# A change to a kernel

A Trainium2 kernel in raw Bass for eight cores. Each change is traced through the code before it is run; then its result is given, and at the end why.

## The inputs

From the reference program:

~~~python
kernel_name = 'mk_macaron_d1_jaxref_2048_098491'
def setup_inputs(seed: int = 0):
    np.random.seed(seed)
    _w = jnp.asarray
    def _L0_attn_setup():
        import jax, jax.numpy as jnp
        import numpy as np
        EMBED_DIM = 2048
        NUM_HEADS = 32
        HEAD_DIM = EMBED_DIM // NUM_HEADS
        BATCH = 2
        SEQ_LEN = 2048
        key = jax.random.key(seed)
        ks = jax.random.split(key, 5)
        scale = 1.0 / np.sqrt(EMBED_DIM)
        x = jax.random.normal(ks[0], (BATCH, SEQ_LEN, EMBED_DIM), dtype=jnp.float32)
        Wq = jax.random.normal(ks[1], (EMBED_DIM, EMBED_DIM), dtype=jnp.float32) * scale
        Wk = jax.random.normal(ks[2], (EMBED_DIM, EMBED_DIM), dtype=jnp.float32) * scale
        Wv = jax.random.normal(ks[3], (EMBED_DIM, EMBED_DIM), dtype=jnp.float32) * scale
        Wo = jax.random.normal(ks[4], (EMBED_DIM, EMBED_DIM), dtype=jnp.float32) * scale
        return {'x': x, 'Wq': Wq, 'Wk': Wk, 'Wv': Wv, 'Wo': Wo}
    _L0_attn_in = _L0_attn_setup()
    def _L0_ffn_setup():
        import jax, jax.numpy as jnp
        import numpy as np
        EPS = 1e-05
        NUM_BITS = 8
        def _round_ste(x):
            return x + jax.lax.stop_gradient(jnp.round(x) - x)
        def _clamp_ste(x, lo=-1.0, hi=1.0):
            return x + jax.lax.stop_gradient(jnp.clip(x, lo, hi) - x)
        def ternary_quantize(w):
            scale = jnp.maximum(jnp.mean(jnp.abs(w)), EPS)
            q = _clamp_ste(_round_ste(w / scale))
            return scale * q
        def quantized_relu2(x, num_bits=NUM_BITS, eps=EPS):
            x = jnp.square(jax.nn.relu(x))
            xmax = jnp.maximum(jnp.max(x, axis=-1, keepdims=True), eps)
            num_steps = 2 ** num_bits - 1
            return _round_ste(x / xmax * num_steps) / num_steps * xmax
        key = jax.random.key(seed)
        k1, k2, k3 = jax.random.split(key, 3)
        B, S, D = (4, 2048, 2048)
        H = 4 * D
        std = 0.5 * D ** (-0.5)
        x = jax.random.normal(k1, (B, S, D), dtype=jnp.float32)
        c_fc = jax.random.normal(k2, (D, H), dtype=jnp.float32) * std
        c_proj = jax.random.normal(k3, (D, H), dtype=jnp.float32) * std
        return {'x': x, 'c_fc': c_fc, 'c_proj': c_proj}
    _L0_ffn_in = _L0_ffn_setup()
    _d = {
        "L0_attn_x": _L0_attn_in["x"],
        "L0_attn_Wq": _L0_attn_in["Wq"],
        "L0_attn_Wk": _L0_attn_in["Wk"],
        "L0_attn_Wv": _L0_attn_in["Wv"],
        "L0_attn_Wo": _L0_attn_in["Wo"],
        "L0_ffn_c_fc": _L0_ffn_in["c_fc"],
        "L0_ffn_c_proj": _L0_ffn_in["c_proj"],
    }
    _x0 = _d["L0_attn_x"]
    _d["L0_attn_x"] = jax.random.normal(jax.random.fold_in(jax.random.key(seed), 1), (8, 2048, 2048), dtype=_x0.dtype)
    del _x0
    return _d
~~~

## The kernel

This version passes the check below. Parts that the changes do not touch are left out, as marked.

~~~python
import numpy as np
import concourse.bass as bass
import concourse.mybir as mybir
from concourse.bass_utils import run_bass_kernel_spmd
from concourse.alu_op_type import AluOpType as OP
F32 = mybir.dt.float32
BF16 = mybir.dt.bfloat16
FP16 = mybir.dt.float16
FP8 = mybir.dt.float8e4
AF = mybir.ActivationFunctionType
AX = mybir.AxisListType
S = 2048
D = 2048
H = 8192
LN_EPS = 1e-5
T_EPS = 1e-5
NELEM_W = float(D * H)
MAGIC = 12582912.0
RND = 8388608.0
# ... lines 20 to 31 stand in the diff
        self.first = tag == "A"
        def sem(name):
            return nc.alloc_semaphore(f"{tag}_{name}")
        self.v0 = 0 if self.first else 128
        self.u0 = 0 if self.first else 16
        self.h0 = 0 if self.first else 2
        if self.first:
            self.yT = [sem(f"yT{i}") for i in range(4)]
            self.ul = [sem(f"ul{i}") for i in range(2)]
            self.w1ld = [sem(f"w1ld{i}") for i in range(3)]
            self.xm_t = sem("xm_t")
            self.xm_rq = sem("xm_rq")
            self.xm_sq = sem("xm_sq")
            self.xm_d = sem("xm_d")
            self.xm_b = sem("xm_b")
            self.xm_ev = sem("xm_ev")
            self.z1 = sem("z1")
            self.z2 = sem("z2")
            self.z3 = sem("z3")
            self.ust = [sem(f"ust{i}") for i in range(3)]
            self.xl = [sem(f"xl{i}") for i in range(2)]
            self.xadd = sem("xadd")
            self.xst = [sem(f"xst{i}") for i in range(2)]
            self.mm1 = sem("mm1")
            self.relu = sem("relu")
            self.mx = sem("mx")
            self.mm2 = sem("mm2")
            self.ev2 = sem("ev2")
        else:
            self.yT, self.ul, self.w1ld = before.yT, before.ul, before.w1ld
            self.xm_t, self.xm_rq, self.xm_sq = before.xm_t, before.xm_rq, before.xm_sq
            self.xm_d, self.xm_b, self.xm_ev = before.xm_d, before.xm_b, before.xm_ev
            self.z1, self.z2, self.z3 = before.z1, before.z2, before.z3
        if self.first:
            self.wuld = [sem(f"wuld{i}") for i in range(6)]
            self.rx = [sem(f"rx{i}") for i in range(2)]
            self.vl = [sem(f"vl{i}") for i in range(3)]
        else:
            self.wuld, self.rx = before.wuld, before.rx
            self.vl = before.vl + [sem(f"vl{i}") for i in range(3, 7)]
        self.tT = sem("tT")
        self.wpe = sem("wpe")
        self.wsb = sem("wsb")
        self.wad = sem("wad")
        self.wrl = sem("wrl")
        self.wmx = sem("wmx")
        self.wust = [sem(f"wust{i}") for i in range(4)]
        self.sS = sem("sS")
        self.swd = sem("swd")
        self.swp = sem("swp")
        if not self.first:
            self.swst = [sem(f"swst{i}") for i in range(3)]
        self.vpe = sem("vpe")
        self.vsb = sem("vsb")
        self.vev = sem("vev")
        self.rst = [sem(f"rst{i}") for i in range(2)]
    def pairs1(self):
        return 16 if self.first else 32
    def blocks(self):
        return (2, 3) if self.first else (0, 1, 2, 3)
    def item0(self):
        return 64 if self.first else 0
    def bank1(self, role, n, xy):
        return 2 * ((role + (3 if self.first else 0) - n) % 4) + xy
    def bank2(self, role, m, xy):
        return 2 * ((role - m) % 4) + xy
    def w1slot(self, i):
        return (1, 0, 2)[i % 3] if self.first else i % 3
    def w1raw(self, i):
        return self.first or i < 16
    def w1count(self, i):
        before = 0 if self.first else (160, 192, 160)[self.w1slot(i)]
        return before + sum(32 if self.w1raw(k) else 16
                            for k in range(i + 1) if self.w1slot(k) == self.w1slot(i))
    def wulot(self, wi):
        return wi if wi < 2 else 2 + (wi - 2) % 4
    def wucount(self, wi):
        before = 0 if self.first else (16, 16, 224, 224, 208, 208)[self.wulot(wi)]
# ... lines 110 to 112 left out
        before = 0 if self.first or w % k > 2 else (608, 592, 592)[w % k]
# ... lines 114 to 128 left out
        return (0,) * 7
    return (2, 1, 1, 1, 2, 1, 1) if m % 2 == 0 else (2, 2, 2, 1, 0, 0, 0)
def yn_count(t):
    return t + 3 if t < 8 else (1, 2, 1, 2, 11, 12, 3, 4)[t - 8]
def g_tiles():
    items = []
    for cg in range(4):
        for i in range(4 * cg + 4):
            c0 = max(i * 128, cg * 512)
            items.append(("main", cg, i, c0, (cg + 1) * 512 - c0, "D" if i >= 4 * cg else "A"))
        done = [cg - 1] if cg else []
        for g in done + ([3] if cg == 3 else []):
            for j in range(4 * g, 4 * g + 4):
                for b in range(0, j, 4):
                    w = min(4, j - b)
                    eng = "A" if len(items) % 2 else "D"
                    items.append(("mirror", g, j, b * 128, w * 128, eng))
    return items
def build_program():
    nc = bass.Bass("TRN2", target_bir_lowering=False)
    x_h = nc.dram_tensor("x", [S, D], F32, kind="ExternalInput").ap()
    cfc_h = nc.dram_tensor("cfc", [16, 128, 8192], F32, kind="ExternalInput").ap()
    cpj_h = nc.dram_tensor("cpj", [16, 128, 8192], F32, kind="ExternalInput").ap()
    watt_h = nc.dram_tensor("watt", [16, 128, 8192], F32, kind="ExternalInput").ap()
    id_h = nc.dram_tensor("identin", [128, 128], F32, kind="ExternalInput").ap()
    out_h = nc.dram_tensor("out", [S, D], F32, kind="ExternalOutput").ap()
    w1d = nc.dram_tensor("w1d", [16, 128, 16384], FP8).ap()
    w2d = nc.dram_tensor("w2d", [28, 128, 8192], FP8).ap()
    u_d = nc.dram_tensor("u_d", [64, 128, 1024], FP16).ap()
    uw_d = nc.dram_tensor("uw_d", [4, 32, 128, 1024], FP16).ap()
    x1d = nc.dram_tensor("x1d", [S, D], F32).ap()
    x2d = nc.dram_tensor("x2d", [S, D], F32).ap()
    yd = nc.dram_tensor("yd", [S, D], FP16).ap()
    base = 17408
    def at(name, shape, dtype, off):
        return nc.alloc_sbuf_tensor_at(name, shape, dtype, offset=base + off)
    identf = at("identf", [128, 128], F32, 0)
    offm = at("offm", [128, 128], F32, 512)
    onesf = at("onesf", [128, 128], F32, 1024)
    identh = at("identh", [128, 128], FP16, 1536)
    vec = at("vec", [128, 256], F32, 1792)
    pmat = at("pmat", [128, 64], F32, 2816)
    bst = at("bst", [128, 8 * 24], F32, 3072)
    O_MB = 4 * KB
    O_Y0 = 12 * KB
    O_Y1 = 44 * KB
    O_ACC = 76 * KB
    O_W = 140 * KB
    O_Q = 172 * KB
    O_US = 188 * KB
    O_UL = 194 * KB
    O_Z = 198 * KB
    V_SB, V_INV, V_EPSQ, V_C, V_NMAGIC, V_PMAGIC = 0, 2, 4, 5, 6, 7
    V_MX, V_M2, V_RQ, V_SQ, V_T, V_SC = 16, 32, 48, 64, 80, 96
    V_MV, V_VAR, V_STD, V_RS, V_NB, V_TT = 112, 128, 136, 144, 152, 160
    V_DG, V_NM, V_SUM, V_RSUM, V_PART = 168, 184, 200, 216, 232
    LATE = 92
    def col(c, n=1):
        return vec[:, c:c + n]
    mb = [at(f"mb{h}", [128, 1024], F32, O_MB + h * 4 * KB) for h in range(2)]
    yTA = [at(f"yTA{h}", [128, 16 * 1024], FP16, o) for h, o in enumerate((O_Y0, O_Y1))]
    aP = [at(f"aP{h}", [128, 16 * 1024], FP16, o) for h, o in enumerate((O_Y0, O_Y1))]
    acc = at("acc", [128, 8 * 2048], F32, O_ACC)
    xs = [at(f"xs{i}", [128, 2048], F32, O_ACC + i * 8 * KB) for i in range(4)]
    ys = [at(f"ys{i}", [128, 2048], FP16, O_ACC + (32 + 4 * i) * KB) for i in range(4)]
    wp = [at(f"wp{i}", [128, 2048], F32, O_W + i * 8 * KB) for i in range(4)]
    qs = [at(f"qs{i}", [128, 8192], FP8, O_Q + i * 8 * KB) for i in range(2)]
    us = [at(f"us{i}", [128, 1024], FP16, o)
          for i, o in enumerate((O_US, O_US + 2 * KB, O_US + 4 * KB, O_Q + 14 * KB))]
    ul = [at(f"ul{i}", [128, 1024], FP16, O_UL + i * 2 * KB) for i in range(2)]
    zz = [at(f"zz{i}", [128, 1024], F32, O_Z + i * 4 * KB) for i in range(2)]
    tT = [at(f"tT{i}", [128, 8 * 512], FP16, O_ACC + i * 8 * KB) for i in range(3)]
    w1 = [at(f"w1{i}", [128, 14336], FP8, o)
          for i, o in enumerate((O_Q, O_ACC + 24 * KB, O_ACC + 38 * KB))]
    keep = [at(f"keep{i}", [128, 2048], F32, O_Y1 + i * 8 * KB) for i in range(4)]
    junk = [at(f"junk{i}", [128, 2048], BF16, O_ACC + (56 + 4 * i) * KB) for i in range(2)]
# ... lines 205 to 210 stand in the diff
    t3x = at("t3x", [128, 4096], FP8, O_W + 16 * KB)
    sS = [at(f"sS{i}", [128, 16 * 256], FP16, o)
          for i, o in enumerate((O_W, O_Q, O_W + 16 * KB))]
    wu = [at(f"wu{i}", [128, 8192], FP8, o)
          for i, o in enumerate((O_W + 8 * KB, O_W + 24 * KB, O_ACC, O_ACC + 8 * KB,
                                 O_ACC + 16 * KB, O_ACC + 24 * KB))]
    acw = at("acw", [128, 4 * 2048], F32, O_ACC + 32 * KB)
    xr = [at(f"xr{i}", [128, 2048], F32, o) for i, o in enumerate((O_MB, O_Z))]
    vl = [at(f"vl{i}", [128, 1024], FP16, o)
          for i, o in enumerate((O_UL, O_UL + 2 * KB, O_US + 4 * KB, O_W + 8 * KB, O_W + 10 * KB,
                                 O_W + 12 * KB, O_W + 14 * KB))]
    yna = at("yna", [128, 8 * 2048], FP16, O_Y0)
# ... lines 223 to 229 stand in the diff
    def ynat(t):
        return yna[:, t * 2048:(t + 1) * 2048] if t < 8 else ynb[t - 8][:]
    G16 = at("G16", [128, 16 * 2048], FP16, O_ACC)
    Pm = [at(f"Pm{i}", [128, 8 * 2048], BF16, o) for i, o in enumerate((O_W, O_Y0))]
    wsm = at("wsm", [128, 16 * 2048], BF16, O_ACC)
    Mm = [at(f"Mm{i}", [128, 8 * 2048], BF16, o) for i, o in enumerate((O_W, O_Y0))]
    Nm = at("Nm", [128, 16 * 2048], BF16, O_ACC)
    wb = [at(f"wb{i}", [128, 8192], BF16, O_Y1 + i * 16 * KB) for i in range(2)]
    wst = [at(f"wst{i}", [128, 2048], F32, O_Q + i * 8 * KB) for i in range(2)]
    xt = [at(f"xt{i}", [128, 2048], F32, O_W + i * 8 * KB) for i in range(3)]
    y2 = [at(f"y2{i}", [128, 2048], FP16, O_W + (24 + 4 * i) * KB) for i in range(2)]
    yTt = [at(f"yTt{i}", [128, 2048], FP16, o)
           for i, o in enumerate((O_Z, O_Z + 4 * KB, O_US, O_US + 4 * KB))]
    ps = nc.alloc_psum_tensor("ps", [128, 4096], F32)
    def bank(b, n=512):
        return ps[:, b * 512:b * 512 + n]
    A = Ffn(nc, "A")
    Cc = Ffn(nc, "C", A)
# ... lines 248 to 254 stand in the diff
    s_qst = [sem(f"qst{i}") for i in range(2)]
    s_sign2 = sem("sign2")
    s_tq = sem("tq")
    s_t3 = sem("t3")
    s_q2st = [sem(f"q2st{i}") for i in range(3)]
    s_tst = [sem(f"tst{i}") for i in range(TQ)]
    s_xr = [sem(f"xr{i}") for i in range(2)]
    s_xs = [sem(f"xs{i}") for i in range(4)]
    s_lv = sem("lv")
    s_ls = sem("ls")
    s_lc = sem("lc")
    s_ynorm = sem("ynorm")
    s_turn = sem("turn")
    s_part = sem("part")
    s_tot = sem("tot")
    s_scale = sem("scale")
    s_yn = sem("yn")
    s_yv = sem("yv")
    s_yd = [sem(f"yd{i}") for i in range(2)]
    g_pe = sem("g_pe")
    g_evA = sem("g_evA")
    g_evD = sem("g_evD")
    s_wst = [sem(f"wst{i}") for i in range(2)]
    s_cva = sem("cva")
    s_wo = sem("wo")
    s_wv = sem("wv")
    p_pe = sem("p_pe")
    p_ev = sem("p_ev")
    sc_pe = sem("sc_pe")
    sc_mx = sem("sc_mx")
    sc_exp = sem("sc_exp")
    sc_rs = sem("sc_rs")
    m_pe = sem("m_pe")
    m_ev = sem("m_ev")
    n_pe = sem("n_pe")
    n_ev = sem("n_ev")
    s_yTt = [sem(f"yTt{i}") for i in range(4)]
    s_xt = [sem(f"xt{i}") for i in range(3)]
    s_x2 = [sem(f"x2{i}") for i in range(3)]
    o_pe = sem("o_pe")
    o_ev = sem("o_ev")
    s_y2 = sem("y2")
    GT = g_tiles()
    g_val = []
    counts = {"A": 0, "D": 0}
    g_after = {}
    for it in GT:
        counts[it[5]] += 1
        g_val.append(counts[it[5]])
        if it[0] == "main":
            g_after[it[1]] = dict(counts)
    g_total = dict(counts)
    def pe_mm1_slab(te, s):
        if s == 0:
            for i in range(4):
                te.wait_ge(A.yT[i], 32)
        for jl in range(4):
            for tb in range(2):
                n = s * 8 + jl * 2 + tb
                if n >= NBANK:
                    te.wait_ge(A.mx, n - NBANK + 1)
                for dc in range(16):
                    if jl % 2 == 0 and tb == 0 and dc % 8 == 0:
                        te.wait_ge(s_sign, 4 * s + jl + dc // 8 + 1)
                    o = ((1, 2), (0, 3))[jl // 2][dc // 8] * 2048 + (dc % 8) * 256 + (jl % 2) * 128
                    i = te.matmul(bank(n % NBANK), qs[s % 2][:, o:o + 128],
                                  yTA[0][:, dc * 1024 + tb * 512:dc * 1024 + (tb + 1) * 512],
                                  start=(dc == 0), stop=(dc == 15))
                i.then_inc(A.mm1, 1)
    def pe_w1_pair(te, F, h, i, n, mid):
        slab = w1[F.w1slot(i)]
        y = yTA[h]
        d0 = [y[:, c * 1024:(c + 1) * 1024] for c in range(16)]
        def moving(op, c):
            if op == 0:
                return d0[c][:, 0:512]
# ... lines 331 to 412 left out
    def pe_mm2_slab(te, kp, dp):
        i2 = kp * 4 + dp
        te.wait_ge(s_sign2, 8 * (i2 + 1))
        for tc in range(8):
# ... lines 417 to 419 left out
            elif n2 < 4:
                te.wait_ge(A.wad, 92)
            elif n2 < NBANK:
# ... lines 423 to 433 left out
    def pe_w2_pair(te, F, m, mid):
# ... lines 435 to 447 left out
        for k, (op, role, fresh) in enumerate(SLOTS):
            wi = m * 7 + k
            for xy in range(2):
                if xy == 0:
                    te.wait_ge(F.wuld[F.wulot(wi)], F.wucount(wi))
                if k == 0 and xy == 0:
# ... lines 454 to 457 left out
                    elif not F.first:
                        te.wait_ge(F.wad, 6 * (last - 1 + m) + 6)
                    elif m == 1:
                        te.wait_ge(A.ev2, 128)
                if k == 1:
                    if m >= 1:
                        te.wait_ge(F.vev, 14 * (m - 1) + 7 + xy)
                    elif not F.first:
# ... lines 466 to 474 left out
                if k == 3:
                    if m >= 1:
                        te.wait_ge(F.vev, 14 * (m - 1) + 13 + xy)
                    elif not F.first:
# ... lines 479 to 603 left out
                    te.wait_ge(p_ev, n - 7)
                for k in range(16):
                    i = te.matmul(bank(n % 8), G16[:, k * 2048 + dc * 128:k * 2048 + (dc + 1) * 128],
                                  wb[fq % 2][:, k * 512:(k + 1) * 512],
                                  start=(k == 0), stop=(k == 15))
                i.then_inc(p_pe, 1)
    def pe_scores(te):
        te.wait_ge(p_ev, 64)
        for ec in range(16):
            if ec % 4 == 0:
                te.wait_ge(s_cva, 16 + 4 * (ec // 4 + 1))
            if ec >= 2:
                te.wait_ge(sc_exp, ec - 1)
            wq = wb[(ec // 4) % 2]
            for ft in range(4):
                for dc in range(16):
                    i = te.matmul(bank((ec % 2) * 4 + ft),
                                  wq[:, dc * 512 + (ec % 4) * 128:dc * 512 + (ec % 4 + 1) * 128],
                                  Pm[dc // 8][:, (dc % 8) * 2048 + ft * 512:
                                              (dc % 8) * 2048 + (ft + 1) * 512],
                                  start=(dc == 0), stop=(dc == 15))
            i.then_inc(sc_pe, 1)
    def pe_m(te):
        te.wait_ge(sc_exp, 15)
        for gq in range(4):
            for fc in range(16):
                n = gq * 16 + fc
                if n == 4:
                    te.wait_ge(sc_exp, 16)
                if n >= 8:
                    te.wait_ge(m_ev, n - 7)
                for ec in range(16):
                    if fc == 0:
                        te.wait_ge(s_wo, gq * 16 + ec + 1)
                    if n == 0 and ec == 15:
                        te.wait_ge(sc_exp, 16)
                    i = te.matmul(bank(n % 8), wsm[:, ec * 2048 + fc * 128:ec * 2048 + (fc + 1) * 128],
                                  wb[gq % 2][:, ec * 512:(ec + 1) * 512],
                                  start=(ec == 0), stop=(ec == 15))
                i.then_inc(m_pe, 1)
    def pe_n(te):
        te.wait_ge(m_ev, 64)
        for dq in range(4):
            te.wait_ge(s_wv, 4 * (dq + 1))
            for dl in range(4):
                for gq in range(4):
                    n = (dq * 4 + dl) * 4 + gq
                    if n >= 8:
                        te.wait_ge(n_ev, n - 7)
                    for fc in range(16):
                        i = te.matmul(bank(n % 8),
                                      wb[dq % 2][:, fc * 512 + dl * 128:fc * 512 + (dl + 1) * 128],
                                      Mm[fc // 8][:, (fc % 8) * 2048 + gq * 512:
                                                  (fc % 8) * 2048 + (gq + 1) * 512],
                                      start=(fc == 0), stop=(fc == 15))
                    i.then_inc(n_pe, 1)
    def pe_o(te):
        te.wait_ge(n_ev, 64)
        for t in range(16):
            te.wait_ge(s_yTt[t % 4], 16 * (t // 4 + 1))
            for gq in range(4):
                n = t * 4 + gq
                if n >= 8:
                    te.wait_ge(o_ev, n - 7)
                for dc in range(16):
                    i = te.matmul(bank(n % 8), yTt[t % 4][:, dc * 128:(dc + 1) * 128],
                                  Nm[:, dc * 2048 + gq * 512:dc * 2048 + (gq + 1) * 512],
                                  start=(dc == 0), stop=(dc == 15))
                i.then_inc(o_pe, 1)
    def tensor_program(te):
        pe_ffn(te, A)
        pe_gram(te)
        pe_p(te)
        pe_scores(te)
        pe_m(te)
        pe_n(te)
# ... lines 680 to 689 stand in the diff
                se.wait_ge(s_wfree, k - 1)
        se.activation(out=out[:], in_=piece(k)[:], func=AF.Abs, bias=0.0, scale=1.0,
                      accum_out=pmat[:, p:p + 1]).then_inc(s_wfree, 1)
    def act_sign(se, k, u):
        s = u // 4
        done = 4 * s + ORD.index(u % 4) + 1
        se.wait_ge(s_r, done)
        if u % 4 == ORD[0] and s >= 2:
            se.wait_ge(A.mm1, 8 * (s - 1))
            se.wait_ge(s_qst[s % 2], 16 * (s // 2))
        i = se.activation(out=qs[s % 2][:, (u % 4) * 2048:(u % 4 + 1) * 2048], in_=piece(k)[:],
                          func=AF.Sign, bias=col(V_NMAGIC), scale=1.0, saturate=False)
        i.then_inc(s_sign, 1)
# ... lines 703 to 709 stand in the diff
                      bias=col(V_PMAGIC), scale=col(V_INV + 1)).then_inc(s_r, 1)
    def act_sign2(se, k):
        i2 = k // 8
        se.wait_ge(s_r, 64 + k + 1)
        if k % 8 == 0:
            if i2 == 0:
                se.wait_ge(A.wpe, 14 * 14)
            if i2 == 2:
                se.wait_ge(s_wfree, 192)
            if i2 >= 3:
                se.wait_ge(A.mm2, 8 * (i2 - 2))
                se.wait_ge(s_tq, 3 * ((i2 - 3) // 2 + 1))
                se.wait_ge(s_t3, (i2 - 3) // 2 + 1)
                se.wait_ge(s_q2st[i2 % 3], q2count(i2 - 3))
        if i2 == 1 and k % 8 == 6:
            se.wait_ge(A.wust[3], 16 * 16)
        se.activation(out=qs2[i2 % 3][:, (k % 8) * 1024:(k % 8 + 1) * 1024], in_=wp2[k % 4][:],
                      func=AF.Sign, bias=col(V_NMAGIC), scale=1.0,
                      saturate=False).then_inc(s_sign2, 1)
    def q2count(i2):
        return 16 * sum(2 - i % 2 for i in range(i2 % 3, i2 + 1, 3))
    def act_relu(se, n):
        w = n // 2
        if n % 2 == 0 and w >= 3:
            se.wait_ge(A.ust[w % 3], 16 * (w // 3))
        se.wait_ge(A.mm1, n + 1)
        se.activation(out=us[w % 3][:, (n % 2) * 512:(n % 2 + 1) * 512], in_=bank(n % NBANK),
                      func=AF.Relu, bias=0.0, scale=1.0).then_inc(A.relu, 1)
    def act_w1_copy(se, F, n, q):
        k = (0, 1, 2)[q // 2]
        xy = q % 2
        se.wait_ge(F.wpe, 14 * n + 2 * k + xy + 1)
        if n >= 1:
            se.wait_ge(F.wmx, 8 * (n - 1) + q + 1)
            se.wait_ge(F.wrl, 8 * (n - 1) + q + 1)
        elif not F.first and q == 0:
            se.wait_ge(o_pe, 64)
        role = (RA, RC, RA)[k]
        se.activation(out=sb1[q][:], in_=bank(F.bank1(role, n, xy)), func=AF.Copy, bias=0.0,
                      scale=1.0).then_inc(F.wsb, 1)
    def act_w1_relu(se, F, n, q):
        k, xy = q // 2, q % 2
        jl = xy + (0, 2, 0, 2)[k]
        half = (0, 1, 1, 0)[k]
        if k in (0, 1):
            if n >= 1:
                se.wait_ge(F.wust[jl], 16 * n)
            elif F.first and jl < 3:
                se.wait_ge(A.ust[jl], 16 * (22, 21, 21)[jl])
            elif F.first:
                se.wait_ge(s_qst[1], 128)
        if k < 3:
            se.wait_ge(F.wad, 6 * n + q + 1)
            src = sb1[(0, 1, 2, 3, 4, 5)[q]][:]
        else:
            se.wait_ge(F.wpe, 14 * n + 13 + xy)
            src = bank(F.bank1(RA, n, xy))
        se.activation(out=us[jl][:, half * 512:(half + 1) * 512], in_=src, func=AF.Relu,
                      bias=0.0, scale=1.0).then_inc(F.wrl, 1)
    def act_w2_copy(se, F, m, q):
        k = q // 2
        xy = q % 2
        se.wait_ge(F.vpe, 14 * m + 2 * k + xy + 1)
        if m >= 1:
            se.wait_ge(F.vev, 14 * (m - 1) + q + 1)
        elif q == 0:
            if F.first:
                se.wait_ge(s_q2st[1], q2count(13))
                se.wait_ge(s_tq, 21)
                se.wait_ge(s_t3, 7)
                for i in (0, 1, 3):
                    se.wait_ge(F.wust[i], 16 * 16)
            else:
                for i in range(4):
                    se.wait_ge(F.wust[i], 16 * 32)
        role = (RA, RC, RA)[k]
        se.activation(out=sb2[q][:], in_=bank(F.bank2(role, m, xy)), func=AF.Copy, bias=0.0,
                      scale=1.0).then_inc(F.vsb, 1)
    def act_square(se, F, v):
        se.wait_ge(F.z1, F.v0 + v + 1)
        se.activation(out=zz[v % 2][:], in_=zz[v % 2][:], func=AF.Square, bias=0.0,
                      scale=1.0).then_inc(F.z2, 1)
    def act_xmax_sqrt(se, F, h):
        se.wait_ge(F.xm_rq, F.h0 + h + 1)
        se.activation(out=col(V_SQ + h * 8, 8), in_=col(V_RQ + h * 8, 8), func=AF.Sqrt,
                      bias=0.0, scale=1.0).then_inc(F.xm_sq, 1)
# ... lines 796 to 798 left out
        se.activation(out=mb[h][:], in_=ps[:, lo * 512:lo * 512 + 1024], func=AF.Copy, bias=0.0,
                      scale=1.0).then_inc(F.xm_ev, 1)
# ... lines 801 to 803 left out
        se.activation(out=col(V_STD + half * 4, 4), in_=col(V_VAR + half * 4, 4), func=AF.Sqrt,
                      bias=0.0, scale=1.0).then_inc(s_ls, 1)
# ... lines 806 to 821 left out
        se.dma_start(out=xr[t % 2][:], in_=x1d[t * 128:(t + 1) * 128, :]).then_inc(s_xr[t % 2], 16)
# ... lines 823 to 827 left out
        se.activation(out=ynat(t), in_=xr[t % 2][:], func=AF.Identity, bias=col(V_NB + t),
                      scale=col(V_RS + t)).then_inc(s_yn, 1)
# ... lines 830 to 845 left out
    def act_ffn(se, F):
# ... lines 847 to 917 left out
        early = 0
        for m in range(pairs):
# ... lines 920 to 922 left out
            def squares(q):
                nonlocal v, late, early
# ... lines 925 to 935 left out
                if first and m >= 6 and q >= 3:
                    act_norm1_early(se, early)
                    if early < 6:
                        act_xr(se, early + 2)
                    early += 1
# ... lines 941 to 1005 left out
        act_ffn(se, Cc)
    def dve_rstd(ve, c, n, o):
        std, var = col(V_STD + c, n), col(V_VAR + c, n)
        rs, tt = col(V_RS + o, n), col(V_TT + c, n)
        ve.reciprocal(out=rs, in_=std)
        ve.drain()
        ve.tensor_mul(out=tt, in0=rs, in1=rs)
        ve.drain()
        ve.tensor_mul(out=tt, in0=tt, in1=var)
        ve.drain()
        ve.tensor_scalar(out=tt, in0=tt, scalar1=-0.5, scalar2=1.5, op0=OP.mult, op1=OP.add)
        ve.drain()
        ve.tensor_mul(out=rs, in0=rs, in1=tt)
        ve.drain()
        mean = vec[:, V_MV + 2 * c:V_MV + 2 * (c + n)].rearrange("p (n k) -> p n k", k=2)[:, :, 0]
        return ve.scalar_tensor_tensor(out=col(V_NB + o, n), in0=mean, scalar=-1.0, in1=rs,
                                       op0=OP.mult, op1=OP.mult)
    def dve_aggr(ve, c, b):
        ve.bn_aggr(out=vec[:, V_MV + 2 * c:V_MV + 2 * c + 2], in_=bst[:, b * 24:(b + 1) * 24])
    def dve_var(ve, c, n):
        var = vec[:, V_MV + 2 * c:V_MV + 2 * (c + n)].rearrange("p (n k) -> p n k", k=2)[:, :, 1]
        return ve.tensor_scalar(out=col(V_VAR + c, n), in0=var, scalar1=LN_EPS, scalar2=None,
                                op0=OP.add)
    def dve_ln0_stats(ve, j):
        for t in (2 * j, 2 * j + 1):
            ve.wait_ge(s_xs[t % 4], 16 * (t // 4 + 1))
            for c in range(4):
                ve.bn_stats(out=bst[:, (t % 2) * 24 + c * 6:(t % 2) * 24 + c * 6 + 6],
                            in_=xs[t % 4][:, c * 512:(c + 1) * 512])
        ve.drain()
        dve_aggr(ve, 0, 0)
        dve_aggr(ve, 1, 1)
        ve.drain()
        dve_var(ve, 0, 2).then_inc(s_lv, 1)
    def dve_ln0_norm(ve, j):
        ve.wait_ge(s_ls, j + 1)
        dve_rstd(ve, 0, 2, 0)
        ve.drain()
        for t in (2 * j, 2 * j + 1):
            if t >= 4:
                ve.wait_ge(A.yT[t % 4], 16 * (t // 4))
            ve.tensor_scalar(out=ys[t % 4][:], in0=xs[t % 4][:], scalar1=col(V_RS + t % 2),
                             scalar2=col(V_NB + t % 2), op0=OP.mult,
                             op1=OP.add).then_inc(s_ynorm, 1)
    def dve_turn0(ve, t):
        ve.wait_ge(s_turn, t + 1)
        dst = yTA[0][:].rearrange("p (k c) -> p k c", c=1024)
        for b in range(4):
            ve.tensor_copy(out=dst[:, 4 * b:4 * b + 4, t * 128:(t + 1) * 128],
                           in_=bank((t % 2) * 4 + b).rearrange("p (k c) -> p k c", c=128)
                           ).then_inc(A.yT[t % 4], 4)
    def dve_mean(ve, wi):
        ve.wait_ge(s_wfree, 64 if wi == 0 else 192)
        ve.tensor_reduce(out=col(V_PART + wi), in_=pmat[:], axis=AX.X, op=OP.add).then_inc(s_part, 1)
    def dve_scale(ve, wi):
        ve.wait_ge(s_tot, wi + 1)
        sb = col(V_SB + wi)
        ve.tensor_scalar(out=sb, in0=mean_at(wi), scalar1=1.0 / NELEM_W,
                         scalar2=T_EPS, op0=OP.mult, op1=OP.max)
        ve.drain()
        ve.reciprocal(out=col(V_INV + wi), in_=sb)
        ve.drain()
        if wi == 0:
            ve.tensor_mul(out=col(V_C), in0=sb, in1=sb)
            ve.drain()
            ve.reciprocal(out=col(V_EPSQ), in_=col(V_C))
            ve.drain()
            i = ve.tensor_scalar(out=col(V_EPSQ), in0=col(V_EPSQ), scalar1=T_EPS, scalar2=None,
                                 op0=OP.mult)
        else:
            ve.tensor_mul(out=col(V_C), in0=col(V_C), in1=sb)
            ve.drain()
            i = ve.tensor_scalar(out=col(V_C), in0=col(V_C), scalar1=0.5 / 255.0, scalar2=None,
                                 op0=OP.mult)
        i.then_inc(s_scale, 1)
        ve.drain()
    def dve_round_w(ve, k, u):
# ... lines 1083 to 1089 stand in the diff
        ve.wait_ge(A.relu, n + 1)
        m = mb[0][:, (n % 2) * 512:(n % 2 + 1) * 512]
        if n < 2:
            i = ve.tensor_scalar(out=m, in0=bank(n % NBANK), scalar1=0.0, scalar2=None, op0=OP.max)
        else:
            ve.wait_ge(A.mx, n - 1)
            i = ve.tensor_tensor(out=m, in0=bank(n % NBANK), in1=m, op=OP.max)
        i.then_inc(A.mx, 1)
    def mean_at(wi):
        b = 6 if wi == 0 else A.bank1(RD, 13, 0)
        return ps[:, b * 512:b * 512 + 1]
    def scan_bank(F, h):
        if F.first:
            return F.bank1(RD, 1, 0) if h == 0 else 0
        return F.bank1(RD, 17, 0) if h == 0 else F.bank2(RD, 1, 0)
    def spread_bank(F, h):
        if F.first:
            return F.bank1(RD, 4, 0) if h == 0 else 0
        return F.bank1(RD, 20, 0) if h == 0 else F.bank2(RD, 3, 0)
    def dve_w1_add(ve, F, n, q):
        k, xy = q // 2, q % 2
        slot = (6, 8, 10)[k] + xy
        role = (RB, RA, RC)[k]
        ve.wait_ge(F.wpe, 14 * n + slot + 1)
        own = (0, 2, 4)[k] + xy
        ve.wait_ge(F.wsb, 6 * n + own + 1)
        ve.tensor_tensor(out=sb1[own][:], in0=bank(F.bank1(role, n, xy)), in1=sb1[own][:],
                         op=OP.add).then_inc(F.wad, 1)
    def dve_w1_max(ve, F, n, q):
        h = 1 if F.first else n // 16
        k, xy = q // 2, q % 2
        half = (0, 1, 1, 0)[k]
        m = mb[h][:, half * 512:(half + 1) * 512]
        if k < 3:
            ve.wait_ge(F.wad, 6 * n + q + 1)
            src = sb1[q][:]
        else:
            ve.wait_ge(F.wrl, 8 * n + q + 1)
            src = bank(F.bank1(RA, n, xy))
        if n % 16 == 0 and q in (0, 2):
            i = ve.tensor_scalar(out=m, in0=src, scalar1=0.0, scalar2=None, op0=OP.max)
        else:
            ve.wait_ge(F.wmx, 8 * n + q)
            i = ve.tensor_tensor(out=m, in0=src, in1=m, op=OP.max)
        i.then_inc(F.wmx, 1)
    def dve_w1_t(ve, F, h, q):
        yv = yTA[h][:].rearrange("p (k c) -> p k c", c=1024)
        b11, b12 = yv[:, 0:8, 0:512], yv[:, 0:8, 512:1024]
        b21, b22 = yv[:, 8:16, 0:512], yv[:, 8:16, 512:1024]
        t0 = 0 if F.first else 4 * h
        tv = [t[:].rearrange("p (k c) -> p k c", c=512) for t in tT]
        if q == 0:
            out, x, y = tv[0], b12, b11
        if q == 1:
            ve.wait_ge(F.tT, t0 + 1)
            out, x, y = tv[1], b22, tv[0]
        if q == 2:
            out, x, y = tv[2], b22, b12
        if q == 3:
            ve.wait_ge(F.tT, t0 + 3)
            out, x, y = b12, b21, tv[1]
        if not F.first and h == 1 and q < 3:
            ve.wait_ge(F.wpe, 14 * 15 + (4, 6, 10)[q])
        ve.tensor_tensor(out=out, in0=x, in1=y, op=OP.subtract).then_inc(F.tT, 1)
    def dve_w1_pair(ve, F, n, fill):
        fill(0)
        for k in range(3):
            for xy in range(2):
                dve_w1_add(ve, F, n, 2 * k + xy)
            for xy in range(2):
                dve_w1_max(ve, F, n, 2 * k + xy)
            fill(k + 1)
        for xy in range(2):
            dve_w1_max(ve, F, n, 6 + xy)
    def dve_w1_s(ve, F, i):
        slab = w1[F.w1slot(i)]
        a11, a12, a22, s1, s2, s3, a21 = [slab[:, b * 2048:(b + 1) * 2048] for b in range(7)]
        ve.wait_ge(F.w1ld[F.w1slot(i)], F.w1count(i))
        ve.tensor_tensor(out=s1, in0=a21, in1=a22, op=OP.add, saturate=False).then_inc(F.swd, 1)
        ve.wait_ge(F.swd, 2 * i + 1)
        ve.tensor_tensor(out=s2, in0=s1, in1=a11, op=OP.subtract,
                         saturate=False).then_inc(F.swd, 1)
        ve.tensor_tensor(out=s3, in0=a11, in1=a21, op=OP.subtract,
                         saturate=False).then_inc(F.swp, 1)
        ve.wait_ge(F.swd, 2 * i + 2)
        ve.wait_ge(F.swp, 2 * i + 1)
        ve.tensor_tensor(out=a21, in0=a12, in1=s2, op=OP.subtract,
                         saturate=False).then_inc(F.swp, 1)
    def dve_tq(ve, pr, q):
# ... lines 1179 to 1203 left out
        if pr == 0 and q < 2:
            ve.wait_ge(s_wfree, 192)
        elif q == 1:
            ve.wait_ge(s_tst[1], 32 * pr)
        ve.tensor_tensor(out=tq[q % 2][:], in0=x, in1=y, op=OP.subtract,
                         saturate=False).then_inc(s_tq, 1)
# ... lines 1210 to 1213 left out
        ve.tensor_reduce(out=mx, in_=ps[:, lo * 512:lo * 512 + 1024].rearrange("p (t k) -> p t k", k=128),
                         axis=AX.X, op=OP.max)
        ve.drain()
        ve.tensor_mul(out=m2, in0=mx, in1=mx)
        ve.drain()
        ve.tensor_scalar(out=m2, in0=m2, scalar1=col(V_EPSQ), scalar2=None, op0=OP.max)
        ve.drain()
        ve.reciprocal(out=rq, in_=m2)
        ve.drain()
        ve.tensor_scalar(out=rq, in0=rq, scalar1=255.0, scalar2=None,
                         op0=OP.mult).then_inc(F.xm_rq, 1)
# ... lines 1225 to 1227 left out
        ve.reciprocal(out=tt, in_=sq)
        ve.drain()
        ve.tensor_mul(out=tt, in0=tt, in1=rq)
        ve.drain()
        ve.tensor_add(out=tt, in0=tt, in1=sq)
        ve.drain()
        ve.tensor_scalar(out=tt, in0=tt, scalar1=0.5, scalar2=None, op0=OP.mult)
# ... lines 1235 to 1240 left out
        ve.tensor_scalar(out=col(V_SC + h * 8, 8), in0=col(V_M2 + h * 8, 8), scalar1=col(V_C),
                         scalar2=None, op0=OP.mult)
# ... lines 1243 to 1261 left out
        ve.tensor_tensor(out=zz[v % 2][:].rearrange("p (k c) -> p k c", c=512),
                         in0=ld[:].rearrange("p (k c) -> p k c", c=512), in1=m,
                         op=OP.mult).then_inc(F.z1, 1)
    def dve_round_a(ve, F, v):
        g, jl = v // 16, v % 16
        ve.wait_ge(F.z2, F.v0 + v + 1)
        if F.first:
            if jl == 0:
                if g == 0:
                    ve.wait_ge(F.mm1, 128)
                elif g == 1:
                    ve.wait_ge(F.wpe, 14 * 16)
                elif g < 6:
# ... lines 1275 to 1277 left out
        elif jl == 0:
# ... lines 1279 to 1282 left out
        ve.tensor_scalar(out=aP[g % 2][:, jl * 1024:(jl + 1) * 1024], in0=zz[v % 2][:],
                         scalar1=RND, scalar2=RND, op0=OP.add,
                         op1=OP.subtract).then_inc(F.z3, 1)
# ... lines 1286 to 1316 left out
        ve.tensor_tensor(out=out, in0=x, in1=y, op=op).then_inc(F.sS, 1)
# ... lines 1318 to 1330 left out
        ve.scalar_tensor_tensor(out=a, in0=bank(PLAIN2[n2 % NBANK]), scalar=col(V_SC + tc),
                                in1=a, op0=OP.mult, op1=OP.add).then_inc(A.ev2, 1)
# ... lines 1333 to 1340 left out
        ve.tensor_tensor(out=a, in0=a, in1=xq[b % 2][:], op=OP.add).then_inc(A.xadd, 1)
    def dve_w2_ev(ve, F, m, e):
# ... lines 1343 to 1357 left out
        else:
# ... lines 1359 to 1361 left out
            elif kg == 1:
                ve.wait_ge(F.vev, 14 * (m - 2) + e + 1)
            src = bank(F.bank2((RB, RA, RC, RA)[e // 2 - 3], m, xy))
        ve.scalar_tensor_tensor(out=a, in0=src, scalar=sc, in1=a, op0=OP.mult,
                                op1=OP.add).then_inc(F.vev, 1)
# ... lines 1367 to 1643 left out
        ve.tensor_copy(out=identh[:], in_=identf[:])
        ve.tensor_scalar(out=offm[:], in0=identf[:], scalar1=-1.0, scalar2=1.0, op0=OP.mult,
                         op1=OP.add)
# ... lines 1647 to 1664 left out
        to = w2d[(kp // 2 * 2 + np_) * 7:(kp // 2 * 2 + np_) * 7 + 7]
# ... lines 1666 to 1675 left out
            gp.wait_ge(s_tq, 3 * pr + 2)
            gp.dma_start(out=to[2][:, c:c + 4096], in_=tq[1][:]).then_inc(s_tst[1], 16)
            gp.wait_ge(s_tq, 3 * pr + 3)
            gp.dma_start(out=to[6][:, c:c + 4096], in_=tq[0][:]).then_inc(s_tst[0], 16)
            gp.wait_ge(s_t3, pr + 1)
            if pr < 7:
                gp.dma_start(out=to[4][:, c:c + 4096], in_=tq[1][:]).then_inc(s_tst[1], 16)
            else:
                gp.dma_start(out=to[4][:, c:c + 4096], in_=t3x[:]).then_inc(s_tst[0], 16)
    def pool_w1_s(gp, F, i):
        slab = w1[F.w1slot(i)]
        if not F.first:
            gp.wait_ge(F.swp, 2 * i + 2)
            gp.dma_start(out=w1d[i][:, 8192:16384],
                         in_=slab[:, 6144:14336]).then_inc(F.swst[i % 3], 16)
    def pool_x1(gp, dp, g):
        gp.wait_ge(A.ev2, 96 + 8 * dp + 4 * g + 4)
        rows = x1d[g * 512:(g + 1) * 512, dp * 512:(dp + 1) * 512]
        src = acc[:].rearrange("p (t c) -> p t c", c=2048)[:, 4 * g:4 * g + 4, dp * 512:(dp + 1) * 512]
        gp.dma_start(out=rows.rearrange("(t p) c -> p t c", p=128), in_=src).then_inc(A.xst[g], 16)
    def pool_y(gp, t):
        gp.wait_ge(s_yv if t in (10, 11, 14, 15) else s_yn, yn_count(t))
        gp.dma_start(out=yd[t * 128:(t + 1) * 128, :], in_=ynat(t)).then_inc(s_yd[t % 2], 16)
    def pool_ffn(gp, F, dst):
        n = 0
        if F.first:
            for s in range(16):
                gp.wait_ge(s_sign, 4 * (s + 1))
                gp.dma_start(out=w1d[s][:, 0:8192], in_=qs[s % 2][:]).then_inc(s_qst[s % 2], 16)
                if s == 15:
                    pool_w1_s(gp, F, 0)
                for jl in range(4):
                    pool_u(gp, s * 4 + jl)
        for n in range(F.pairs1()):
            if n < 15:
                pool_w1_s(gp, F, n + 1)
            for jl in range(4):
                pool_uw(gp, F, n, jl)
        if F.first:
            for i2 in range(16):
                pool_q2(gp, i2)
                if i2 >= 12:
                    for g in range(2):
                        pool_x1(gp, i2 - 12, g)
        for m in range(4 * len(F.blocks())):
            if (m // 2) % 2 == 0:
                continue
            tb = F.blocks()[m // 4]
            np_ = m % 2
            if F.first and m >= 6:
                for t in range(4 * (m - 6), 4 * (m - 5)):
                    pool_y(gp, t)
            for tile in range(4):
                gp.wait_ge(F.vev, 14 * m + 11 + tile)
                t = tb * 4 + tile
                gp.dma_start(out=dst[t * 128:(t + 1) * 128, np_ * 1024:(np_ + 1) * 1024],
                             in_=acw[:, tile * 2048 + np_ * 1024:tile * 2048 + (np_ + 1) * 1024]
                             ).then_inc(F.rst[np_], 16)
            if F.first and np_:
                for tile in range(4):
                    pool_y(gp, tb * 4 + tile)
    def pool_program(gp):
        pool_ffn(gp, A, x1d)
        for t in range(16):
            if t == 15:
                pool_w1_s(gp, Cc, 0)
            gp.wait_ge(o_ev, 4 * (t + 1))
            gp.dma_start(out=x2d[t * 128:(t + 1) * 128, :],
                         in_=xt[t % 3][:]).then_inc(s_x2[t % 3], 16)
        pool_ffn(gp, Cc, out_h)
    def piece_src(k):
        src = cfc_h if k < 128 else cpj_h
        k %= 128
        sl = 15 - k // 4 if k < 64 else (k - 64) // 4
        return src[sl, :, (k % 4) * 2048:(k % 4 + 1) * 2048]
    def sp_piece(sy, k):
# ... lines 1752 to 1760 stand in the diff
        if t == 8:
            sy.wait_ge(s_wfree, 64)
        sy.dma_start(out=xs[t % 4][:], in_=x_h[t * 128:(t + 1) * 128, :]).then_inc(s_xs[t % 4], 16)
    def sp_turn(sy, F, src, t):
        dst = yTA[t // 8][:].rearrange("p (k c) -> p k c", c=1024)[:, :, (t % 8) * 128:(t % 8 + 1) * 128]
        sy.dma_start(out=dst, in_=src[:], transpose=True).then_inc(F.yT[t % 4], 16)
    def sp_turn0(sy, t):
        sy.wait_ge(s_ynorm, t + 1)
        if t == 8:
            sy.wait_ge(s_sign, 8)
        sp_turn(sy, A, ys[t % 4], t)
    def sp_piece2(sy, k):
        if k >= 4:
            sy.wait_ge(s_sign2, k - 3)
        else:
            sy.wait_ge(s_wfree, 192)
        sy.dma_start(out=wp2[k % 4][:],
                     in_=cpj_h[k // 8, :, (k % 8) * 1024:(k % 8 + 1) * 1024]
                     ).then_inc(s_wld[k % 4], 16)
    def sp_w1(sy, F, i):
        slot = F.w1slot(i)
        if F.first:
            if i == 0:
                sy.wait_ge(s_ynorm, 16)
            if i == 2:
                for q in range(4):
                    sy.wait_ge(F.yT[q], 64)
            if i == 1:
                sy.wait_ge(A.mm1, 128)
                for q in range(2):
                    sy.wait_ge(s_qst[q], 128)
            sy.wait_ge(s_qst[i % 2], 16 * (i // 2 + 1))
        elif i == 0:
            sy.wait_ge(s_wv, 16)
        elif i < 3:
            sy.wait_ge(o_pe, 64)
        if i >= 3:
            sy.wait_ge(F.wpe, 14 * (i - 2))
            if not F.first and i - 3 < 16:
                sy.wait_ge(F.swst[i % 3], 16 * ((i - 3) // 3 + 1))
        if F.w1raw(i):
            sy.dma_start(out=w1[slot][:, 12288:14336],
                         in_=w1d[i][:, 0:2048]).then_inc(F.w1ld[slot], 16)
            sy.dma_start(out=w1[slot][:, 0:6144],
                         in_=w1d[i][:, 2048:8192]).then_inc(F.w1ld[slot], 16)
            return
        sy.wait_ge(F.swst[(i - 16) % 3], 16 * ((i - 16) // 3 + 1))
        sy.dma_start(out=w1[slot][:],
                     in_=w1d[i - 16][:, 2048:16384]).then_inc(F.w1ld[slot], 16)
    def sp_u(sy, F, v):
        k = 2 if v < NUL else len(F.vl)
        w = v - NUL
        if v < NUL:
            if v >= 2:
                sy.wait_ge(F.z1, F.v0 + v - 1)
        elif w >= k:
            sy.wait_ge(F.z1, F.v0 + v - k + 1)
        elif w < 2:
            sy.wait_ge(F.z1, F.v0 + NUL - 1 + w)
        elif w == 2:
            sy.wait_ge(F.wust[2], 16 * F.pairs1())
        else:
            sy.wait_ge(F.vpe, 2)
        if v < F.item0():
            sy.wait_ge(F.ust[v % 3], 16 * (v // 3 + 1))
            src = u_d[v]
        else:
            j = v - F.item0()
            tb, kg, q = F.blocks()[j // 32], (j // 16) % 2, 2 * (j % 16)
            jc = (2 * kg + (q % 16) // 8) * 16 + (8 if q >= 16 else 0) + q % 8
            n = jc // 4 + (16 if tb >= 2 and not F.first else 0)
            for i in (jc % 4, jc % 4 + 1):
                sy.wait_ge(F.wust[i], 16 * (n + 1))
            src = uw_d[tb, jc // 2]
        if v < NUL:
            sy.dma_start(out=ul[v % 2][:], in_=src).then_inc(F.ul[v % 2], 16)
        else:
            sy.dma_start(out=vl[w % k][:], in_=src).then_inc(F.vl[w % k], 16)
    def sp_wu(sy, F, wi):
# ... lines 1840 to 1849 left out
        elif wi == 1:
# ... lines 1851 to 1853 left out
        elif wi < 6:
# ... lines 1855 to 1868 left out
        sy.dma_start(out=wu[slot][:], in_=w2d[(kg * 2 + np_) * 7 + op]).then_inc(F.wuld[slot], 16)
# ... lines 1870 to 1883 left out
        sy.dma_start(out=dst, in_=rows.rearrange("(t p) c -> p t c", p=128)).then_inc(F.rx[np_], 16)
# ... lines 1885 to 1890 left out
        sy.dma_start(out=xq[b % 2][:],
                     in_=x_h[tc * 128:(tc + 1) * 128, dp * 512:(dp + 1) * 512]
                     ).then_inc(A.xl[b % 2], 16)
# ... lines 1894 to 1978 left out
    def sp_wst(sy, r):
# ... lines 1980 to 1982 left out
        elif r - 2 < 32:
            sy.wait_ge(s_cva, r - 1)
        elif r - 2 < 48:
# ... lines 1986 to 1988 left out
        sy.dma_start(out=wst[r % 2][:],
                     in_=watt_h[n, :, (r % 4) * 2048:(r % 4 + 1) * 2048]).then_inc(s_wst[r % 2], 16)
# ... lines 1991 to 1997 left out
        sy.dma_start(out=dst, in_=yd[t * 128:(t + 1) * 128, :],
                     transpose=True).then_inc(s_yTt[t % 4], 16)
# ... lines 2000 to 2005 left out
        sy.dma_start(out=xt[t % 3][:], in_=x1d[t * 128:(t + 1) * 128, :]).then_inc(s_xt[t % 3], 16)
# ... lines 2007 to 2028 left out
        sy.dma_start(out=identf[:], in_=id_h).then_inc(s_const, 16)
# ... lines 2030 to 2063 left out
~~~

## The check

Each version is built for the chip and then run in the instruction-level simulator with its race detector on. The run must end, and the outputs must be finite and agree with the reference within bounds. A version can fail by a data race, a semaphore race, a deadlock, NaN or inf, wrong values, a read of memory that it has not written, or a refusal by the build. The simulator fills memory that was never written with NaN and refuses most reads of bytes that still belong to an earlier tile.

## Change 1, to the kernel above

~~~diff
--- before.py
+++ after.py
@@ -20,12 +20,16 @@
 KB = 1024
 NBANK = 6
 TQ = 2
+RING_LESS = (80, 80, 64, 64)
 def piece_val(k):
+    if k < 54:
+        return 16 * (k // 6 + 1)
+    early = RING_LESS[k % 4]
     if k < 64:
-        return 16 * (k // 4 + 1)
+        return 16 * (k // 4 + 1) - early
     if k < 68:
-        return 16 * 16
-    return 16 * (k // 4 - 1)
+        return 16 * 16 - early
+    return 16 * (k // 4 - 1) - early
 class Ffn:
     def __init__(self, nc, tag, before=None):
         self.tag = tag
@@ -205,6 +209,7 @@
     sb1 = [at(f"sb1{i}", [128, 512], F32, O_ACC + (52 + 2 * i) * KB) for i in range(6)]
     sb2 = [at(f"sb2{i}", [128, 512], F32, O_Q + (8 + 2 * i) * KB) for i in range(6)]
     qs2 = qs + [at("qs2", [128, 8192], FP8, O_W)]
+    wx = [at(f"wx{i}", [128, 2048], F32, O_Q + i * 8 * KB) for i in range(2)]
     wp2 = [at(f"wp2{i}", [128, 1024], F32, o) for i, o in
            enumerate((O_W + 8 * KB, O_W + 12 * KB, O_W + 16 * KB, O_W + 28 * KB))]
     tq = [at(f"tq{i}", [128, 4096], FP8, O_W + (20 + 4 * i) * KB) for i in range(TQ)]
@@ -223,7 +228,11 @@
     ynb = [at(f"ynb{i}", [128, 2048], FP16, O_W + o * KB)
            for i, o in enumerate((8, 12, 24, 28, 0, 4, 16, 20))]
     xq = [at(f"xq{i}", [128, 512], F32, O_US + 2 * i * KB) for i in range(2)]
+    def wld(k):
+        return s_wld[k % 6 if k < 54 else k % 4]
     def piece(k):
+        if k < 54:
+            return (wp + wx)[k % 6]
         if 56 <= k < 60:
             return keep[k - 56]
         return keep[k - 68] if 68 <= k < 72 else wp[k % 4]
@@ -248,7 +257,7 @@
     sem = nc.alloc_semaphore
     s_const = sem("const")
     s_cst2 = sem("cst2")
-    s_wld = [sem(f"wld{i}") for i in range(4)]
+    s_wld = [sem(f"wld{i}") for i in range(6)]
     s_wfree = sem("wfree")
     s_r = sem("r")
     s_sign = sem("sign")
@@ -680,10 +689,10 @@
         pe_o(te)
         pe_ffn(te, Cc)
     def act_mean(se, k, wi, p):
-        se.wait_ge(s_wld[k % 4], piece_val(k))
+        se.wait_ge(wld(k), piece_val(k))
         if wi == 1 and p == 0:
             se.wait_ge(s_part, 1)
-        out = wp[k % 4]
+        out = piece(k)
         if 56 <= k < 64:
             out = junk[k % 2]
             if k >= 58:
@@ -703,7 +712,7 @@
         se.wait_ge(s_sign, done)
         se.nop().then_inc(s_wfree, 1)
     def act_round2(se, k):
-        se.wait_ge(s_wld[k % 4], 736 + 16 * (k // 4 + 1))
+        se.wait_ge(s_wld[k % 4], 736 - RING_LESS[k % 4] + 16 * (k // 4 + 1))
         if k == 0:
             se.wait_ge(s_scale, 2)
         se.activation(out=wp2[k % 4][:], in_=wp2[k % 4][:], func=AF.Identity,
@@ -1083,7 +1092,7 @@
         if k < 68:
             ve.wait_ge(s_wfree, k - 3)
         if k < 68 or k >= 72:
-            ve.wait_ge(s_wld[k % 4], piece_val(k))
+            ve.wait_ge(wld(k), piece_val(k))
         ve.tensor_scalar(out=piece(k)[:], in0=piece(k)[:], scalar1=col(V_INV + u // 64),
                          scalar2=MAGIC, op0=OP.mult, op1=OP.add).then_inc(s_r, 1)
     def dve_max(ve, n):
@@ -1752,9 +1761,11 @@
         if 72 <= k < 132:
             back = 8 if k < 76 else 4
             sy.wait_ge(s_wfree, 4 * ((k - back) // 4) + ORD.index(k % 4) + 1)
-        elif k >= 4:
+        elif k >= 54:
             sy.wait_ge(s_wfree, k - 3)
-        sy.dma_start(out=piece(k)[:], in_=piece_src(k)).then_inc(s_wld[k % 4], 16)
+        elif k >= 6:
+            sy.wait_ge(s_wfree, k - 5)
+        sy.dma_start(out=piece(k)[:], in_=piece_src(k)).then_inc(wld(k), 16)
     def sp_x0(sy, t):
         if t >= 4:
             sy.wait_ge(s_ynorm, t - 3)
~~~

### Trace

1. The hunks, in order.
   - `RING_LESS` and `piece_val`: wait values on `s_wld` for k < 54, 54 to 63, 64 to 67 and above.
   - `wx`: two F32 [128, 2048] tiles at `O_Q` and `O_Q + 8 KB`, over `qs`.
   - `wld(k)`: semaphore k % 6 below 54, else k % 4. `piece(k)`: six-slot ring `wp + wx` below 54.
   - `s_wld`: four semaphores become six.
   - `act_mean`: the wait uses `wld(k)`, and the output is `piece(k)` instead of `wp[k % 4]`.
   - `act_round2`: the base 736 drops by `RING_LESS[k % 4]`.
   - `dve_round_w`: the wait uses `wld(k)`.
   - `sp_piece`: k from 6 to 53 waits `s_wfree >= k - 5`; from 54 to 63 the old `k - 3` remains; the increment goes to `wld(k)`.

2. Counts inside the ring. `return 16 * (k // 6 + 1)` gives 16 for k = 0 to 5, 80 for k = 27 (semaphore 3, fifth load) and 144 for k = 48 to 53. Since 54 = 9 * 6, each of the six semaphores ends the ring at 144. Each load adds 16, so the values match.

3. Counts after the ring, with semaphores 0 to 3 each at 144.
   - k = 54, semaphore 2: real value 160; formula 16 * 14 - 64 = 160.
   - k = 55, semaphore 3: 160; 224 - 64 = 160.
   - k = 56 and 57, semaphores 0 and 1: 160; 240 - 80 = 160.
   - k = 58 and 59: 176; 240 - 64 = 176.
   - k = 60 and 61: 176; 256 - 80 = 176. k = 62 and 63: 192; 256 - 64 = 192.
   
   Different subtractions are right because semaphores 2 and 3 receive one more load (54 and 55) than 0 and 1.

4. Counts later. Pieces 64 to 67 reuse 60 to 63, and `16 * 16 - early` yields 176, 176, 192, 192, the totals of step 3. k = 72 gives 16 * 17 - 80 = 192, one load above 176. The last, k = 191, gives 736 - 64 = 672 on semaphore 3. `act_round2` starts from 736 minus the same entry and adds 16 per `sp_piece2` load, which still increments `s_wld[k % 4]`. The bases agree on all four.

5. Can two increments of one semaphore be in flight with a wait that either could meet? The Trainium skill's DMA page warns that two DMAs in flight on one semaphore can fill each other's count, so every reuse needs a check. In the ring, load k waits `s_wfree >= k - 5`, so pieces 0 to k - 6 are finished, and piece k - 6 is the earlier user of that semaphore. At the seam:
   - k = 54, semaphore 2, earlier user 50: waits 51, meaning 0 to 50 finished.
   - k = 55, semaphore 3, earlier user 51: waits 52.
   - k = 56, semaphore 0, earlier user 48: waits 53. k = 57, semaphore 1, earlier user 49: waits 54.
   - k = 58 waits 55 and its earlier user is 54; k = 59 waits 56 against 55.
   - k = 60 to 63 wait 57 to 60 against 56 to 59.
   
   `act_mean` increments `s_wfree` once per piece on its activation, after waiting for that piece's full count. Every earlier wait is therefore behind the next increment. The `k >= 54` threshold fits exactly for 54 and 55.

6. Is a ring buffer overwritten while in use? Within the ring, k = 6 writes `wp[0]` after `s_wfree >= 1`; k = 28 writes `wx[0]` (28 % 6 = 4) after 23, so 22 is done; k = 53 writes `wx[1]` after 48, so 47 is done. At the seam, `wp[2]` for k = 54 was last used by k = 50 and `wp[3]` for 55 by k = 51; step 5's waits cover both with nothing to spare. k = 60 and 61 write `wp[0]` and `wp[1]`, last used by 48 and 49. k = 62 and 63 write `wp[2]` and `wp[3]`, last used by 54 and 55, with waits of 59 and 60. Pieces 56 to 59 go to `keep`, as before.

7. Does the in-place output hit the right tile? With `out = piece(k)`, k = 4 reads and writes `wx[0]`; the old `wp[0]` would have damaged piece 0's slot, which load 6 may be filling. For 56 to 63 `out = junk[k % 2]` still overrides, so the raw values needed as pieces 64 to 71 survive. For wi = 1, k is 128 or more and `piece(k)` is `wp[k % 4]`, the former output. The operand shapes are equal.

8. What else lives in `O_Q` to `O_Q + 16 KB` this early? `wx` fills 172 to 188 KB after `base`, ending where `O_US` begins. Sharing those bytes: `qs`, `w1[0]`, `us[3]`, part of `sb2`, `sS[1]`, `wst`. `xs`, `ys` and `junk` are in `O_ACC`, and `keep` is in `O_Y1`, so LayerNorm loads do not meet `wx`. `w1[0]` is A's slot for i = 1, whose load waits `A.mm1 >= 128`. `us[3]`, `sb2`, `sS[1]` and `wst` belong to later phases of the program. The first six loads need no wait because nothing printed uses these bytes before them.

9. Can `act_sign` write `qs` while `wx` is live? For s = 0 and 1 it has no slot wait, only `se.wait_ge(s_r, done)`. `s_r` comes from `dve_round_w`, whose scale `V_INV` is written in `dve_scale`; `dve_scale` waits `s_tot`, the total of the partial sums made after `dve_mean` passed `s_wfree >= 64`. Also, the first round (k = 64) directly waits `s_wfree >= 61`, past piece 53. The last `wx` activations (52 and 53) and their DMAs are complete before any sign write. The `qs` readers, matmul and the `w1d` store, wait `s_sign`, so they see sign bytes, never F32 leftovers.

10. `dve_round_w` for k = 64 reads `wp[0]`, loaded as piece 60, under `s_wld[0] >= 176`, plus `s_wfree >= 61`, which shows its mean read finished. k = 67 reads `wp[3]` under 192 and 64. Pieces 68 to 71 use `keep`, whose means are done by then; the `k < 68 or k >= 72` condition skips only their load wait.

11. Could SP block for ever? The call order in SP's program is left out, but the diff does not alter it. Waits for k from 4 to 53 are removed or lowered (k = 20 waits 15 rather than 17), and from 54 they are unchanged. Each `act_mean(k)` needs only load k and its older conditions; load 54 needs 51 completed means, all on loads already issued. No new cycle arises.

12. Build matters. `wld` is called only after `s_wld` is bound, and `wp + wx` is six tiles. The printed allocations give about 155 semaphores, under the 256 on the core, of which some are reserved. The new activation output is F32 in SBUF at an aligned 8 KB offset, legal for ScalarE.

13. Weighing. No printed line yields a miscount, an early overwrite or a blocked queue. The riskiest access is the seam: load 54 into `wp[2]` on semaphore 2, both last used by piece 50. It closes with `sy.wait_ge(s_wfree, k - 3)`, which is 51. The `qs` overlay closes through `s_r`. Residual risk is an unprinted user of `s_wld` or the `O_Q` bytes. The forecast is a pass.

Verdict before the run: it passes the check (chance of passing: 93 in 100).

### Result

The version passed the check.

## Why change 1 passed

A near version failed with a semaphore race:

~~~text
SemaphoreRace: Activation (I-31162) waits for semaphore $187 wld0 >= 160, which can be met by SP (I-37163) (incremented it to 160) and also by SP (I-37167) (incremented it to 176): on hardware the wait may pass after either.
~~~

From that version to this one:

~~~diff
--- before.py
+++ after.py
@@ -21,7 +21,7 @@
 NBANK = 6
 TQ = 2
-RING_LESS = (64, 64, 80, 80)
+RING_LESS = (80, 80, 64, 64)
 def piece_val(k):
-    if k < 56:
+    if k < 54:
         return 16 * (k // 6 + 1)
     early = RING_LESS[k % 4]
@@ -230,7 +230,7 @@
     xq = [at(f"xq{i}", [128, 512], F32, O_US + 2 * i * KB) for i in range(2)]
     def wld(k):
-        return s_wld[k % 6 if k < 56 else k % 4]
+        return s_wld[k % 6 if k < 54 else k % 4]
     def piece(k):
-        if k < 56:
+        if k < 54:
             return (wp + wx)[k % 6]
         if 56 <= k < 60:
@@ -1762,5 +1762,5 @@
             back = 8 if k < 76 else 4
             sy.wait_ge(s_wfree, 4 * ((k - back) // 4) + ORD.index(k % 4) + 1)
-        elif k >= 56:
+        elif k >= 54:
             sy.wait_ge(s_wfree, k - 3)
         elif k >= 6:
~~~

The riskiest place is the seam, where the six-slot ring hands over to four semaphores. Each reuse of a semaphore must be ordered after the wait on its earlier count, or after the increments which that wait counted.

In the near version the ring ran to k = 55. Piece 54 used `s_wld[54 % 6]`, semaphore 0, and took it to 160. Piece 56 used `s_wld[56 % 4]`, again semaphore 0, and took it to 176. Load 56 waited only `s_wfree >= 53`, so pieces 0 to 52 were finished and 54 could still be in flight. The message shows this: `wld0 >= 160` can be met by the increment to 160 or to 176. By `piece_val`, the Activation is `act_mean` of piece 54, whose wait on semaphore 0 is 160.

With `k < 54` in `wld`, piece 54 uses semaphore 2, last used by piece 50. `elif k >= 54:` makes its load wait 51, which covers 50. Load 56 then follows piece 48 on semaphore 0 and waits 53; load 58 follows 54 and waits 55. `RING_LESS = (80, 80, 64, 64)` fits the counts, since semaphores 2 and 3 now carry loads 54 and 55.

The deciding rule comes from the message, and the DMA skill page agrees: increments of two DMAs in flight on one semaphore can fill each other's count.

The trace in hindsight. The forecast was right. Step 5 decided it: it paired each seam load with the earlier user of its semaphore, 54 with 50 under a wait of 51 and 56 with 48 under 53. The counts of steps 3 and 4 recompute, including 160 for k = 54 to 57 and 672 for k = 191. Step 12's 155 semaphores also recount.

Step 9 has one slip that does not change its conclusion: it calls k = 64 the first round. `pe_mm1_slab` reads quarter 1 of the slab after the first `s_sign` count, so quarter 1 is signed first, and `act_sign` waits `s_r` in that same order. The first round is therefore k = 65, which waits `s_wfree >= 62`, still past piece 53.

Step 9's route through `s_tot` crosses left-out lines, but the direct `s_wfree` wait of the first round, at least 61 for any k from 64 to 67, closes the `qs` overlay without them. Steps 8 and 11 rested on the unprinted SP order and users of the `O_Q` bytes. The pass settles those doubts for the simulator; a chip run is not run.

To carry over. When a load ring changes its number of slots partway, list for each load around the seam the previous load on the same semaphore, and check that the load's wait covers that earlier piece's consumer, or at least the increments which the consumer's wait counted. Then recount the totals per semaphore.
